# Completion tracking of the row gathers: hand-allocated semaphores and an explicit wait on the Activation queue in place of Tile's own

A Trainium2 kernel in Tile, reviewed for correctness before it was run.

## The reference

~~~python
import numpy as np
import jax
import jax.numpy as jnp
def _softmax(x, axis=-1):
    return jax.nn.softmax(x, axis=axis)
def _gelu(x):
    return jax.nn.gelu(x, approximate=True)
def _silu(x):
    return jax.nn.silu(x)
def _sigmoid(x):
    return jax.nn.sigmoid(x)
def _layernorm(x, axis=-1, eps=1e-05):
    m = jnp.mean(x, axis=axis, keepdims=True)
    v = jnp.var(x, axis=axis, keepdims=True)
    return (x - m) / jnp.sqrt(v + eps)
def _scatter_add(tgt, idx, src, axis=0):
    return tgt.at[idx].add(src)
def _segment_sum(src, seg, n):
    return jax.ops.segment_sum(src, seg, n)
kernel_name = 'mk_gnn_preln_d1_gnn_r8_851e41'
def setup_inputs(seed: int=0):
    np.random.seed(seed)
    _w = jnp.asarray
    def _rec_inputs():
        import jax
        import jax.numpy as jnp
        _gk = jax.random.key(seed)
        x = -0.000202 + 1 * jax.random.normal(jax.random.fold_in(_gk, 1), (12500, 128), jnp.float32)
        src = jax.random.randint(jax.random.fold_in(_gk, 2), (200000,), 0, 12500, jnp.int32)
        dst = jnp.minimum((12500 * jax.random.uniform(jax.random.fold_in(_gk, 3), (200000,)) ** 2.0).astype(jnp.int32), 99999)
        _o = jnp.argsort(dst, stable=True)
        src = src[_o]
        dst = dst[_o]
        edge_attr_64 = 0.000155561 + 1.00019 * jax.random.normal(jax.random.fold_in(_gk, 11), (200000, 64), jnp.float32)
        return (x, src, dst, edge_attr_64)
    x, src, dst, edge_attr_64 = _rec_inputs()
    def _L0_gnn_setup():
        import jax, jax.numpy as jnp
        import numpy as np
        N_NODES, N_EDGES = (6250, 75000)
        NODE_DIM, EDGE_DIM = (128, 64)
        H, HD = (4, 32)
        key = jax.random.key(seed)
        k = jax.random.split(key, 6)
        node_features = jax.random.normal(k[0], (N_NODES, NODE_DIM), jnp.float32)
        edge_indices = jax.random.randint(k[1], (2, N_EDGES), 0, N_NODES, jnp.int32)
        edge_features = jax.random.normal(k[2], (N_EDGES, EDGE_DIM), jnp.float32)
        W_node = jax.random.normal(k[3], (H * HD, NODE_DIM), jnp.float32) / np.sqrt(NODE_DIM).astype(np.float32)
        W_edge = jax.random.normal(k[4], (H * HD, EDGE_DIM), jnp.float32) / np.sqrt(EDGE_DIM).astype(np.float32)
        a = jax.random.normal(k[5], (H, 3 * HD), jnp.float32)
        return {'node_features': node_features, 'edge_indices': edge_indices, 'edge_features': edge_features, 'W_node': W_node, 'W_edge': W_edge, 'a': a}
    _L0_gnn_all = _L0_gnn_setup()
    _L0_gnn_in = {k: v for k, v in _L0_gnn_all.items() if k in ('W_node', 'W_edge', 'a')}
    del _L0_gnn_all
    return {'x': x, 'src': src, 'dst': dst, 'edge_attr_64': edge_attr_64, 'L0_gnn_W_node': _L0_gnn_in['W_node'], 'L0_gnn_W_edge': _L0_gnn_in['W_edge'], 'L0_gnn_a': _L0_gnn_in['a']}
def reference(x, src, dst, edge_attr_64, L0_gnn_W_node, L0_gnn_W_edge, L0_gnn_a):
    import jax
    import jax.numpy as jnp
    def _L0_gnn_ref(node_features, edge_indices, edge_features, W_node, W_edge, a):
        import jax, jax.numpy as jnp
        import numpy as np
        N_NODES, N_EDGES = (6250, 75000)
        NODE_DIM, EDGE_DIM = (128, 64)
        H, HD = (4, 32)
        num_nodes = node_features.shape[0]
        num_edges = edge_indices.shape[1]
        h = (node_features @ W_node.T).reshape(num_nodes, H, HD)
        e = (edge_features @ W_edge.T).reshape(num_edges, H, HD)
        src, tgt = (edge_indices[0], edge_indices[1])
        h_src = h[src]
        h_tgt = h[tgt]
        att_in = jnp.concatenate([h_src, h_tgt, e], axis=-1)
        att = jnp.sum(att_in * a, axis=-1)
        att = jnp.where(att > 0, att, 0.2 * att)
        m = jnp.maximum(jax.ops.segment_max(att, tgt, num_segments=num_nodes), 0.0)
        ex = jnp.exp(att - m[tgt])
        ones = jnp.ones((num_edges,), node_features.dtype)
        deg = jax.ops.segment_sum(ones, tgt, num_segments=num_nodes)
        denom = jax.ops.segment_sum(ex, tgt, num_segments=num_nodes) + (num_edges - deg)[:, None] * jnp.exp(-m)
        w = ex / denom[tgt]
        h_prime = jax.ops.segment_sum(w[:, :, None] * h_src, tgt, num_segments=num_nodes)
        return h_prime.reshape(num_nodes, H * HD)
    edge_index = jnp.stack([src, dst])
    h = jnp.maximum(_layernorm(x, axis=-1), 0.0)
    x = x + _L0_gnn_ref(h, edge_index, edge_attr_64, L0_gnn_W_node, L0_gnn_W_edge, L0_gnn_a)
    return x
_drawn_inputs = setup_inputs
def setup_inputs(seed=0):
    import zlib
    import numpy as np
    out = dict(_drawn_inputs(seed))
    spreads = {}
    factors = {}
    for name, (base, spread) in spreads.items():
        noise = np.random.default_rng([zlib.crc32(name.encode()), seed]).standard_normal(out[name].shape)
        drawn = base * np.exp(spread * noise) if base else spread * noise
        out[name] = jnp.asarray(drawn.astype(out[name].dtype))
    for name, factor in factors.items():
        out[name] = (out[name] * factor).astype(out[name].dtype)
    return out
~~~

## The kernel before

This version passed the check below.

Parts that the change does not touch are left out, as marked.

~~~python
from contextlib import ExitStack
from itertools import chain, islice
import concourse.bass as bass
import concourse.tile as tile
from concourse import mybir
from concourse.masks import make_identity
from concourse._compat import with_exitstack
F32 = mybir.dt.float32
BF16 = mybir.dt.bfloat16
I32 = mybir.dt.int32
U8 = mybir.dt.uint8
AF = mybir.ActivationFunctionType
OP = mybir.AluOpType
AX = mybir.AxisListType
P = 128
H, HD = 4, 32
HW = HD + 1
D = H * HD
EPS = 1e-5
SLOPE = 0.2
LN2 = 0.6931471805599453
R_CNT, R_SRC, ROW = H * HW, H * HW + 1, H * HW + 5
J = 4
GE = J * P
NE = GE - 1
WIDE, NARROW = 112, 80
QG = 4
SBG = 16
PIECES = 3
SIDE = PIECES * H
NODE_T = 9
AT_ONCE = 4
RAW, MORE = 4, 2
QUADS = 8
PLACES_BY = 2
PAIR = 2 * QG
KH = PIECES * H
OFFSETS, OFF_K, FAR = 10, 4, 255.0
CLASSES = (22, 4, NARROW), (36, 4, WIDE), (75, 2, WIDE), (None, 1, NARROW)
FOLDS, PARTS = 1, 3
SETS = max(NODE_T, QG * J)
PAD = 1 << 20
# ... lines 43 to 70 left out
):
    nc = tc.nc
    NT = -(-(N + P) // P)
    NP = NT * P
    G = dst_rows.shape[0]
    assert G % QG == 0
    assert x.shape[0] >= max(NP, N + PARTS * WIDE) and x.shape[1] == D == P
    assert PARTS * WIDE >= QG * NARROW
    consts = ctx.enter_context(tc.tile_pool(name="consts", bufs=1))
    dram = ctx.enter_context(tc.tile_pool(name="dram", bufs=1, space=bass.MemoryType.DRAM))
    table = dram.tile([NP, ROW], F32, name="table")
    side = dram.tile([NP, SIDE], BF16, name="side")
    offset = dram.tile([dst.shape[0] // GE, GE], U8, name="offset")
    ident = consts.tile([P, P], F32, name="ident")
    make_identity(nc, ident)
    eps = consts.tile([P, 1], F32, name="eps")
    nc.vector.memset(eps, EPS)
    part = consts.tile([P, 1], F32, name="part")
    nc.gpsimd.iota(part, pattern=[[0, 1]], base=0, channel_multiplier=1,
                   allow_small_or_imprecise_dtypes=True)
    lane = consts.tile([P, WIDE], F32, name="lane")
    nc.gpsimd.iota(lane, pattern=[[1, WIDE]], base=0, channel_multiplier=0,
                   allow_small_or_imprecise_dtypes=True)
    ones = consts.tile([P, P], F32, name="ones")
    nc.vector.memset(ones, 1.0)
    srci = consts.tile([P, G, J], I32, name="srci")
    slot = consts.tile([P, G, J], F32, name="slot")
    all_windows = node_windows(G)
    W = len(all_windows)
    windows_in = {}
    for w, (q, _, _) in enumerate(all_windows):
        windows_in[q] = windows_in.get(q, (w, 0))[0], w + 1 - windows_in.get(q, (w, 0))[0]
    node_at = consts.tile([P, W], F32, name="node_at")
    is_last = consts.tile([P, G, J], BF16, name="is_last")
    base_row = consts.tile([1, W], I32, name="base_row")
    base_side = consts.tile([1, W], I32, name="base_side")
    thru = consts.tile([1, G], F32, name="thru")
    thru_back = consts.tile([1, G], F32, name="thru_back")
    flag = consts.tile([1, 1], I32, name="flag")
    quads = blocks(G, QG)
    nq = len(quads)
    first_fold = nq - FOLDS
    g_fold = quads[first_fold][0]
    assert class_of(first_fold) == (1, NARROW)
    raw = RAW
    assert raw == 4 < nq and MORE < quads[raw][1]
    g_raw = quads[raw][0] + MORE
    raws = lambda q: quads[q][1] if q < raw else MORE if q == raw else 0
    ga_all = consts.tile([P, QUADS, QG, J, ROW], F32, name="ga")
    GA, GATHERED = {}, set()
    def gather(q, rows, width, lo, hi):
        g0, m = quads[q]
        ga = GA[q] = ga_all[:, q % QUADS]
        for i in range(lo, hi):
            n = -(-min(E - (g0 + i) * NE + 1, GE) // P)
            if n < J:
                nc.vector.memset(ga[:, i, n:, :], 0.0)
            for j in range(n):
                came = nc.gpsimd.indirect_dma_start(
                    out=ga[:, i, j, 0:width], out_offset=None, in_=rows,
                    in_offset=bass.IndirectOffsetOnAxis(ap=srci[:, g0 + i, j:j + 1], axis=0))
                if q >= QUADS:
                    tc.add_to_no_dep_group(f"rows{q}", came.ins)
    def held_gather(q, i, rows, width):
        nc.vector.memset(ga_all[0:1, q % QUADS, i, 0, 0:1], 0.0)
        gather(q, rows, width, i, i + 1)
    def together(*steps):
        steps = list(steps)
        while steps:
            steps = [st for st in steps if next(st, steps) is not steps]
    per = SBG // QG
    ends = [2, 2, 3], [3, 3, 2, 2, 1]
    amid = max(nq - sum(ends[0]) - sum(ends[1]), 0)
    supers = []
    for m in ends[0] + [n for _, n in blocks(amid, per)] + ends[1]:
        q0 = sum(supers[-1]) if supers else 0
        supers += [(q0, min(m, nq - q0))] if q0 < nq else []
    of_quad = {q: s for s, (q0, m) in enumerate(supers) for q in range(q0, q0 + m)}
    assert sorted(of_quad) == list(range(nq))
    assert [m for _, m in supers[-3:]] == [2, 2, FOLDS] and quads[-1][1] == QG
    by_tile = lambda d, t0, T: d.rearrange("(p t) c -> p t c", p=P)[:, t0:t0 + T, :]
    with tc.manual_schedule():
        nc.sync.dma_start(srci[:, :g_raw], src_by_edge[:, :g_raw])
        of_head = {}
        for m in sorted({m for _, m in supers}):
            for p in range(-(-m // 2)):
                n = min(2, m - 2 * p) * QG
                to = of_head[m, p] = consts.tile([PAIR * KH, H * m * QG], F32, name=f"of_head{m}_{p}")
                nc.vector.memset(to, 0.0)
                nc.vector.tensor_reduce(
                    to[:n * KH].rearrange("p (h g) -> p h g", h=H)[:, :, p * PAIR:p * PAIR + n],
                    ident[0:n * KH, 0:n * KH].rearrange("p (g k h) -> p h g k", k=PIECES, h=H),
                    AX.X, OP.add)
        amid = consts.tile([P, 3, (QG + 1) * PAIR * KH - KH], BF16, name="pw")
        nc.vector.memset(amid, 0.0)
        by_pair = consts.tile([P, 2 * (PAIR - 1) * KH + KH], F32, name="by_pair")
        mid = (PAIR - 2) * KH
        nc.vector.memset(by_pair, 0.0)
        GATHERED.update(range(raw))
        early = [(q, i) for q in range(raw + 1) for i in range(raws(q))]
        for _ in range(AT_ONCE):
            q, i = early.pop(0)
            gather(q, x, D, i, i + 1)
        n_early = len(early)
        def gather_early():
            q, i = early.pop(0)
            held_gather(q, i, x, D)
        wcat = consts.tile([P, ROW], F32, name="wcat")
        heads_of = lambda t: t[:, 0:H * HW].rearrange("p (h w) -> p h w", w=HW)
        wblk = consts.tile([P, 2 * H], F32, name="wblk")
        with tc.tile_pool(name="prep", bufs=1) as prep, tc.tile_pool(
            name="prep_ps", bufs=1, space=bass.MemoryType.PSUM
        ) as prep_ps:
            wn = prep.tile([P, D], F32, name="wn")
            nc.scalar.dma_start(wn, w_node)
            we = prep.tile([P, P], F32, name="we")
            nc.scalar.dma_start(we, w_edge2)
            ab = prep.tile([P, 3, H], F32, name="ab")
# ... lines 189 to 192 left out
            ws_ps = prep_ps.tile([P, 2, H], F32, name="ws_ps")
            nc.tensor.matmul(ws_ps, wn, ab[:, 0:2, :], start=True, stop=True)
            we_ps = prep_ps.tile([P, H], F32, name="we_ps")
# ... lines 196 to 202 left out
        def statistics(pool, rows, T):
            assert nc.vector.BN_STATS_DIM == 6
            stats = pool.tile([P, SETS, 6], F32, name="stats")
# ... lines 206 to 210 left out
            both = pool.tile([P, SETS, 2], F32, name="both")
            nc.vector.tensor_tensor(both[:, :T, :], two[:, :, 0, 1:3], two[:, :, 1, 1:3], op=OP.add)
            apart = pool.tile([P, SETS], F32, name="apart")
            nc.vector.tensor_tensor(apart[:, :T], two[:, :, 0, 1], two[:, :, 1, 1], op=OP.subtract)
            nc.vector.scalar_tensor_tensor(apart[:, :T], apart[:, :T], D / 4, apart[:, :T],
                                           op0=OP.mult, op1=OP.mult)
            nc.vector.tensor_tensor(apart[:, :T], apart[:, :T], both[:, :T, 1], op=OP.add)
            rstd = pool.tile([P, SETS], F32, name="rstd")
            nc.scalar.activation(rstd[:, :T], apart[:, :T], AF.Sqrt, bias=eps, scale=1 / D)
            nc.vector.reciprocal(rstd[:, :T], rstd[:, :T])
            shift = pool.tile([P, SETS], F32, name="shift")
# ... lines 222 to 230 left out
        RAWS = {}
# ... lines 232 to 245 left out
        def converted(q, psum, turn_pool, copy):
# ... lines 247 to 249 left out
            def turned_over(i):
                hT_ps = psum.tile([P, 512], F32, name="acc")
# ... lines 252 to 254 left out
                hT = turn_pool.tile([P, J, P], F32, name="hT_e", bufs=2)
# ... lines 256 to 258 left out
            for i in range(m):
# ... lines 260 to 262 left out
                for k in range(J // 2):
                    row_ps = psum.tile([P, 512], F32, name="acc")
# ... lines 265 to 275 left out
        stay = ctx.enter_context(tc.tile_pool(name="stay", bufs=1))
        raw_pool = ctx.enter_context(tc.tile_pool(name="raw", bufs=2))
        load = ctx.enter_context(tc.tile_pool(name="load", bufs=3))
        EA, DB, PW = {}, {}, {}
        db_all = stay.tile([P, 2, QG, GE], I32, name="db")
        cont = stay.tile([1, G + 1], F32, name="cont")
        def fetch_features(q):
            g0, m = quads[q]
            ea = EA[q] = load.tile([P, QG // 2, GE], F32, name="ea")
# ... lines 285 to 296 left out
        with tc.tile_pool(name="node", bufs=2) as node, tc.tile_pool(
            name="node_ps", bufs=2, space=bass.MemoryType.PSUM
        ) as node_ps, tc.tile_pool(name="index", bufs=1) as index, tc.tile_pool(
            name="index_ps", bufs=1, space=bass.MemoryType.PSUM
        ) as index_ps:
            di = index.tile([P, G, J], I32, name="di")
            ends_i = index.tile([1, 4 * G + 2 * W], I32, name="ends_i")
            first = index.tile([1, W], F32, name="first")
# ... lines 305 to 307 left out
            def indexed():
                own, end = ends_i[:, 0:G], ends_i[:, G:2 * G]
                of_window = index.tile([1, 2, G], F32, name="of_window")
# ... lines 311 to 329 left out
                for k, of in enumerate((of_window[:, 0], of_window[:, 1], first)):
                    w = index_ps.tile([P, 512], F32, name=f"wide{k}")[:, 0:of.shape[1]]
                    nc.tensor.matmul(w, ones[0:1, :], of, start=True, stop=True)
                    wide_ps.append(w)
                yield
                nc.vector.tensor_scalar(node_at, wide_ps[2], part, None, op0=OP.add)
                yield
                nc.vector.tensor_tensor(slot, di, wide_ps[0].unsqueeze(2).to_broadcast([P, G, J]),
# ... lines 338 to 343 left out
            ends = [3, 6]
            sizes = ends + [n for _, n in blocks(NT - 2 * sum(ends), NODE_T)] + ends[::-1]
            sets = [(sum(sizes[:k]), T) for k, T in enumerate(sizes)]
            assert NT > 2 * sum(ends)
            XT, HN, MV = {}, {}, {}
            tgt = node.tile([P, NT, H], F32, name="tgt", bufs=1)
            def load_nodes(b):
                if b < len(sets):
                    t0, T = sets[b]
                    XT[b] = node.tile([P, NODE_T, D], F32, name="xt", bufs=5)
# ... lines 354 to 357 left out
            def node_scaled(b):
                if b < len(sets):
                    HN[b] = node.tile([P, NODE_T, D], F32, name="hn", bufs=2)
                    yield from scaled(HN[b], XT.pop(b), sets[b][1], *MV.pop(b))
            waiting = []
            def turn_nodes(b, t1, m, row):
                hT_ps = node_ps.tile([P, 512], F32, name="hT_ps")
# ... lines 365 to 367 left out
                hT = node.tile([P, 3, P], F32, name="hT")
                nc.vector.tensor_copy(hT[:, :m, :], hT_ps[:, :m, :])
                waiting.append((b, t1, m, hT, row))
            def node_values():
                b, t1, m, hT, row = waiting.pop(0)
                row_ps = node_ps.tile([P, 512], F32, name="row_ps")
# ... lines 374 to 385 left out
            def pieces():
                tp = node.tile([P, NT, PIECES, H], BF16, name="tp", bufs=1)
# ... lines 388 to 398 left out
            norm_raw = several(1, raw_statistics(raw_pool, 0), raw_scaled(0))
            step, steps = 0, sum(-(-T // 3) for T in sizes) - 9
            for b, (t0, T) in enumerate(sets):
                load_nodes(b + 4)
# ... lines 403 to 406 left out
                row = node.tile([P, NODE_T, ROW], F32, name="row")
# ... lines 408 to 428 left out
    with tc.tile_pool(name="work", bufs=2) as work, \
            tc.tile_pool(name="turned", bufs=1) as turned, \
            tc.tile_pool(name="ps", bufs=1, space=bass.MemoryType.PSUM) as ps:
        XW, LG, TG, TP, AT, U, DR = {}, {}, {}, {}, {}, {}, {}
# ... lines 433 to 436 left out
        const_ps = ps.tile([P, 512], F32, name="const_ps")
# ... lines 438 to 444 left out
        tops = consts.tile([1, H, len(supers) + 1], F32, name="tops")
        nc.vector.memset(tops, 0.0)
        def groups(s):
            q0, m = supers[s]
            g0 = quads[q0][0]
            return g0, quads[q0 + m - 1][0] + quads[q0 + m - 1][1] - g0
        def windows(of, size, w, n):
            return nc.values_load_multi_w_load_instructions(
                of[0:1, w:w + n], engines=[mybir.EngineType.SP], min_val=0, max_val=(N - 1) * size,
                skip_runtime_bounds_check_because="a node's row")[1]
        as_bytes = lambda d: d.bitcast(U8)
# ... lines 456 to 469 left out
        ROWS = {}
        inputs = work.tile([P, 4, QG, D], F32, name="inputs", bufs=1)
# ... lines 472 to 485 left out
        def fetch(q):
# ... lines 487 to 489 left out
            if q not in GATHERED:
                GATHERED.add(q)
                gather(q, table, ROW, raws(q), quads[q][1])
        def fetch_rows(s):
            g0, m = groups(s)
            dr = DR[s] = turned.tile([SBG * H, NE + 2], I32, name="dr", bufs=2)
            nc.sync.dma_start(dr[0:H * m, :],
                              dst_rows[g0:g0 + m, :].unsqueeze(0).to_broadcast([H, m, NE + 2]))
        def open_logits(q):
# ... lines 499 to 502 left out
            AT[q] = work.tile([P, QG, GE], BF16, name="at")
# ... lines 504 to 506 left out
            if i < quads[q][1]:
                place = part_ps if q >= OFFSETS else node_ps[:, at:at + 1]
                nc.vector.tensor_tensor(
                    AT[q][:span, i, :], place[:span].to_broadcast([span, GE]),
                    DB[q][:span, i, :], op=OP.is_equal)
        def place_of(q):
            q0, m = supers[of_quad[q]]
            pair, half = divmod(q - q0, 2)
            return pair, half, half == 1 or q == q0 + m - 1, min(2, m - 2 * pair) * QG * KH
        def logits(q, i):
            if i >= quads[q][1]:
                return
            ea, at = EA[q], AT[q]
            pair, half, full, n = place_of(q)
            lg = LG[q][:n]
            k, span = class_of(q)
            at_row = (half * QG + i) * KH
            if i % 2 == 0:
                begin = (PAIR - 2) * KH - at_row
                nc.tensor.matmul(lg, by_pair[:, begin:begin + n], ea[:, i // 2, :],
                                 start=half == 0 and i == 0, stop=False, skip_group_check=True)
            begin = (i // k + 1) * PAIR * KH - KH - at_row
            nc.tensor.matmul(lg, PW[q][:span, begin:begin + n], at[:span, i, :],
                             start=False, stop=full and i == quads[q][1] - 1,
                             skip_group_check=True)
        def keep_logits(q):
            pair, half, full, n = place_of(q)
            if full and q in LG:
                tg = turned.tile([PAIR * KH, GE], F32, name="tg")
                TG[of_quad[q]] = tg, n, pair
                nc.scalar.copy(tg[:n], LG.pop(q)[:n])
        def select(s):
            if s not in TG:
                return
            tg, n, p = TG.pop(s)
            if not p:
                TP[s] = ps.tile([P, GE], F32, name="t_ps")
            nc.tensor.matmul(TP[s][:groups(s)[1] * H], of_head[supers[s][1], p][:n], tg[:n],
                             start=p == 0, stop=False, skip_group_check=True)
        def add_sources(q):
            s = of_quad[q]
            g0, m = quads[q]
            s0, sm = groups(s)
            keep_logits(q)
            if s not in U:
                U[s] = turned.tile([P, J, SBG * H], F32, name="U", bufs=2)
            u = U[s][:, :, 0:sm * H].rearrange("p j (h g) -> p g j h", h=H)[:, g0 - s0:g0 - s0 + m]
            taken = nc.scalar.copy(u, GA[q][:, :m, :, R_SRC:R_SRC + H])
            if q >= QUADS:
                tc.declare_fence(taken.ins, group=f"rows{q}")
            for kept in (EA, DB, PW, AT):
                del kept[q]
        class acc_pool:
            @staticmethod
            def tile(shape, dtype, name):
                return ps.tile(shape, dtype, name=name, bufs=3)
        XS, XE = {}, {}
        KP = {}
        def keeps(s):
            R = groups(s)[1] * H
            dr = DR.pop(s)
            earlier = dr[:R, 0:NE + 1]
            if 0 < s < len(supers) - 1:
                before_ps = acc_pool.tile([P, GE], F32, name="acc")
                nc.scalar.copy(before_ps[:R], earlier)
                earlier = before_ps[:R]
            kp = KP[s] = turned.tile([SBG * H, GE + 1], F32, name="kp")
            nc.vector.tensor_tensor(kp[:R, 1:GE + 1], dr[:R, 1:NE + 2], earlier,
                                    op=OP.is_equal)
        def softmax(s):
            g0, m = groups(s)
            R = m * H
            kp = KP.pop(s)
            same, same_next = kp[:R, 1:GE], kp[:R, 2:GE + 1]
            if s == len(supers) - 1:
                yield
            flush()
            u = U.pop(s)
            select(s)
            t_ps = TP.pop(s)
            for j in range(J):
                nc.tensor.matmul(t_ps[:R, j * P:(j + 1) * P], u[:, j, :R], ident,
                                 start=False, stop=j == J - 1, skip_group_check=True)
            low = turned.tile([P, NE], F32, name="low")
            nc.scalar.mul(low[:R], t_ps[:R, 1:GE], SLOPE)
            yield
            att = t_ps[:R, 1:GE]
            nc.vector.tensor_tensor(att, att, low[:R], op=OP.max)
            run = turned.tile([SBG * H, GE], F32, name="run")
            nc.vector.memset(run[:R, 0:1], 0.0)
            run_e = run[:R, 1:GE]
            final = s == len(supers) - 1
            if not final:
                nc.scalar.copy(low[:R], att)
            yield
            raw = run_e if final else att
            nc.vector.tensor_tensor_scan(raw, same, att, initial=0.0, op0=OP.mult, op1=OP.max)
# ... lines 604 to 607 left out
            two = turned.tile([SBG * H, 2], F32, name="two")
            for k, at in enumerate((GE - 1, 1)):
                nc.vector.tensor_copy(two[:R, k:k + 1], raw[:, at - 1:at])
            ex_ps = ps.tile([P, 2 * J * SBG * H], F32, name="ex_ps", bufs=2)
# ... lines 612 to 617 left out
            ends = turned.tile([1, 2, H, SBG + 1], F32, name="ends")
# ... lines 619 to 628 left out
            into = turned.tile([1, 2, SBG * H], F32, name="into")
# ... lines 630 to 632 left out
            fac = turned.tile([1, H], F32, name="fac", bufs=2)
# ... lines 634 to 641 left out
            col = turned.tile([SBG * H, 2], F32, name="col")
# ... lines 643 to 648 left out
            ex = turned.tile([SBG * H, GE], F32, name="ex")
# ... lines 650 to 658 left out
            other = acc_pool.tile([P, 512], F32, name="acc")
# ... lines 660 to 662 left out
            if s >= len(supers) - 2:
                XE[s] = turned.tile([P, J, SBG * H], F32, name="xe", bufs=2)
                nc.scalar.copy(XE[s][:, :, 0:R],
                               ex_ps[:, 0:J * SBG * H].rearrange("p (j r) -> p j r", j=J)[:, :, 0:R])
            xs = turned.tile([P, J, SBG * (H + 1)], F32, name="xs", bufs=2)
# ... lines 668 to 706 left out
        def summed(q, i, pt, acc, bank):
            k, span = class_of(q)
            state["before"] = acc
            if k > 1:
                den = work.tile([P, H], F32, name="den_of")
# ... lines 712 to 716 left out
            if i + 1 in parts or i == windows_in[q][1] - 1:
                lo = max([at for at in parts if at <= i], default=0)
                den = work.tile([P, QG, H], F32, name="den")
# ... lines 720 to 722 left out
        HOT, RES = {}, {}
        hot_all = work.tile([P, 3, QG, J, 1 + WIDE], F32, name="hot", bufs=1)
# ... lines 725 to 729 left out
        def mark(q, i, hot):
            span = class_of(q)[1]
            nc.vector.tensor_tensor(
                hot[:, i, :, 1:1 + span],
                lane_ps[:, 0:span].unsqueeze(1).to_broadcast([P, J, span]),
                slot[:, quads[q][0] + i, :].unsqueeze(2).to_broadcast([P, J, span]), op=OP.is_equal)
        def marked(*of):
            for q in of:
                hot = marks(q)
                for i in range(quads[q][1]):
# ... lines 740 to 753 left out
        READY, RESTED, AHEAD = {}, set(), set()
# ... lines 755 to 760 left out
        def sums(q):
# ... lines 762 to 773 left out
            pt = work.tile([P, QG, ROW], F32, name="pt", bufs=3) if k == 1 else None
# ... lines 775 to 779 left out
            def ready(q, i, ga, hot):
                weighed(nc.vector, ga, i, heads(ex)[:, :, :, quads[q][0] + i - s0])
                mark(q, i, hot)
                AHEAD.add((q, i))
            for i in range(m):
                g = g0 + i
# ... lines 786 to 794 left out
                if new:
                    bank = ps.tile([P, 512], F32, name="acc", bufs=3)
# ... lines 797 to 809 left out
                if i % k == 1:
                    carry(q, i - 1, ga, hot, acc, fc, k == 2)
                if i == 2 and QUADS <= q < first_fold - 5 and of_quad[q + 1] == s:
                    READY[q + 1] = marks(q + 1)
                    beside_rows(q + 1)
                    RESTED.add(q + 1)
                if k > 1 and i % k == k - 1:
                    summed(q, i, pt, acc, bank)
                if QUADS <= q < first_fold - 5:
                    if i + 1 < m:
                        ready(q, i + 1, ga, hot)
# ... lines 821 to 824 left out
        SHIFT = {}
        for a in range(first_fold, nq):
            SHIFT[a] = ga_all[:, (a + 2) % QUADS].rearrange("p g j r -> p (g j r)")[
                :, 0:QG * PARTS * (1 + WIDE)].rearrange("p (g b c) -> p g b c", b=PARTS, c=1 + WIDE)
        rel = consts.tile([P, FOLDS, QG, PARTS], F32, name="rel")
        least = consts.tile([P, 1], F32, name="least")
        def relative():
            nc.vector.scalar_tensor_tensor(least, ident[:, 0:1], -float(PAD), part,
                                           op0=OP.mult, op1=OP.add)
            for q in range(first_fold, nq):
                w, n = windows_in[q]
# ... lines 836 to 838 left out
                for b in range(PARTS)[::-1]:
                    nc.vector.tensor_scalar(to[:, :, b], to[:, :, 0], least, -1.0 - b * WIDE,
                                            op0=OP.add, op1=OP.add)
                yield
        def shifts(q, i):
            to = SHIFT[q][:1 + NARROW, i]
            R = 1 + NARROW
# ... lines 846 to 858 left out
        def folded():
# ... lines 860 to 875 left out
            def chunks(q, i):
                bank = ps.tile([P, 512], F32, name="acc", bufs=3)
# ... lines 878 to 881 left out
            def copied(q, i):
                if q not in pts:
                    pts[q] = work.tile([P, QG, ROW], F32, name="pt", bufs=3)
                nc.scalar.copy(pts[q][:1 + NARROW, i], accs.pop((q, i)))
            def fold(q, i, last):
                new = q not in banks
                if new:
                    banks[q] = (ps.tile([P, 512], F32, name="t_ps") if q == nq - 1 else
                                ps.tile([P, 512], F32, name="ex_ps", bufs=2))
# ... lines 891 to 894 left out
            def shares(q):
                acc = banks[q][0:1 + WIDE, 0:PARTS * ROW].rearrange("p (b r) -> p b r", r=ROW)
                state["before"] = banks[q]
                den = work.tile([P, QG, H], F32, name="den")[:1 + WIDE, 0:PARTS]
                nc.scalar.activation(den, acc[:, :, R_SRC:R_SRC + H], AF.Exp, scale=-1.0)
                return q, acc, den
            def finish(q, acc, den):
                R = 1 + WIDE
# ... lines 903 to 906 left out
                nc.vector.scalar_tensor_tensor(den, den, -1.0, val[:, :, :, HD],
                                               op0=OP.mult, op1=OP.add)
                nc.vector.reciprocal(den, den)
                res = work.tile([P, QG, D], F32, name="res")[:R, 0:PARTS]
                nc.vector.tensor_tensor(
                    res.rearrange("p b (h d) -> p b h d", d=HD), val[:, :, :, 0:HD],
                    den.unsqueeze(3).to_broadcast([R, PARTS, H, HD]), op=OP.mult)
                nc.vector.tensor_tensor(res, res, XW[q][:R, 0:PARTS], op=OP.add)
                due["results"].append((nodes_at(out, ROWS[q][0]), as_bytes(res[1:R])))
                issue("results", all_of=True)
# ... lines 917 to 939 left out
        def divide_range(q, den, at, acc):
            issue("results", all_of=True)
            span = class_of(q)[1]
            R = 1 + span
# ... lines 944 to 946 left out
            nc.vector.scalar_tensor_tensor(
                den, acc[:, R_CNT:R_CNT + 1].to_broadcast([R, H]), float(E), den,
                op0=OP.subtract, op1=OP.mult)
            nc.vector.scalar_tensor_tensor(den, den, -1.0, val[:, :, HD], op0=OP.mult, op1=OP.add)
            nc.vector.reciprocal(den, den)
            product = bank[0:R, 256:256 + D]
# ... lines 953 to 955 left out
            if not at:
                RES[q] = work.tile([P, QG, D], F32, name="res")
            res = RES[q][:R, at]
            nc.vector.tensor_tensor(res, product, XW[q][:R, at], op=OP.add)
            due["results"].append((rows_at(out, ROWS[q][at], 4 * D, span), as_bytes(res[1:R])))
        def divide(q, pt, den, lo, hi, since):
# ... lines 962 to 973 left out
            nc.vector.scalar_tensor_tensor(den, den, -1.0, val[:, :, :, HD],
                                           op0=OP.mult, op1=OP.add)
            nc.vector.reciprocal(share_ps[0:R, :n, :], den)
            if not lo:
                RES[q] = work.tile([P, QG, D], F32, name="res")
            res = RES[q][:R, lo:hi]
            nc.vector.tensor_tensor(
                res[:, :n, :].rearrange("p g (h d) -> p g h d", d=HD), val[:, :, :, 0:HD],
                share_ps[0:R, :n, :].unsqueeze(3).to_broadcast([R, n, H, HD]), op=OP.mult)
            nc.vector.tensor_tensor(res[:, :n, :], res[:, :n, :], xw, op=OP.add)
            due["results"] += [(rows_at(out, ROWS[q][lo + i], 4 * D, span),
                                as_bytes(res[1:R, i, :])) for i in range(n)]
            if q >= first_fold - 2:
                issue("results", all_of=True)
        def all_logits(q):
            open_logits(q)
            targets(q, 0)
            if QUADS <= q < first_fold - 5:
                yield
            flush()
            LG[q] = LG.pop(q - 1) if place_of(q)[1] else ps.tile([P, GE], F32, name="lg")
            for i in range(QG):
# ... lines 996 to 998 left out
                if i == 2:
                    select(of_quad[q])
                if i == 0 and q == sum(supers[of_quad[q]]) - 1 and q < first_fold:
                    keeps(of_quad[q])
                issue("weights")
# ... lines 1004 to 1009 left out
                if i == QG - 1 and q + 2 < nq:
                    issue("weights", all_of=True)
                if i or not QUADS <= q < first_fold - 5:
                    yield
            state["logits"] = q
# ... lines 1015 to 1021 left out
        def continued():
            carried = turned.tile([SBG * H, GE], F32, name="run")[0:1, 0:G]
# ... lines 1024 to 1031 left out
            yield
            nc.vector.tensor_scalar(slot[0:1, :, 0], carried, -1.0, None, op0=OP.add)
            yield
            nc.vector.tensor_tensor(is_last[0:1, :, 0], thru_back, carried, op=OP.mult)
# ... lines 1036 to 1039 left out
        def offsets():
            R = dst.shape[0] // GE // OFF_K
            begins = turned.tile([R, OFF_K], I32, name="off_at")
            nc.sync.dma_start(begins, group_first.rearrange("(p k) -> p k", k=OFF_K))
            yield
            at = turned.tile([R, OFF_K], F32, name="off_f")
# ... lines 1046 to 1048 left out
            to = turned.tile([R, OFF_K, GE], U8, name="off_b")
            for k in range(OFF_K):
                rows = turned.tile([P, GE], I32, name="rows")[:R]
# ... lines 1052 to 1059 left out
        def checked():
            yield from relative()
            assert 2 * W <= GE
            rows = turned.tile([P, GE], I32, name="rows")
# ... lines 1064 to 1067 left out
            bad = turned.tile([1, 2, W], F32, name="bad")
# ... lines 1069 to 1072 left out
            nc.vector.tensor_scalar(bad[:, 1, W - 1:W], first[:, W - 1:W], -1.0,
                                    float(N), op0=OP.mult, op1=OP.add)
            yield
            begin = 0
# ... lines 1077 to 1083 left out
            fell = turned.tile([P, -(-G // P)], F32, name="fell")
            nc.vector.memset(fell, 0.0)
            for k, (g0, n) in enumerate(blocks(G, P)):
                rows = turned.tile([P, GE], I32, name="rows")
                nc.scalar.dma_start(rows[:n], dst_rows[g0:g0 + n, 0:NE + 1])
                yield
                falls = turned.tile([P, NE], F32, name="low")
                rows_ps = acc_pool.tile([P, 512], F32, name="acc")[:n, 0:NE]
# ... lines 1092 to 1095 left out
            fell_ps = acc_pool.tile([P, 512], F32, name="acc")[0:1, 0:fell.shape[1]]
            nc.tensor.matmul(fell_ps, ones[:, 0:1], fell, start=True, stop=True)
            worst = turned.tile([1, 3], F32, name="worst")
# ... lines 1099 to 1101 left out
            yield
            nc.vector.tensor_tensor(worst[:, 2:3], worst[:, 0:1], worst[:, 1:2], op=OP.add)
            nc.vector.tensor_scalar(worst[:, 2:3], worst[:, 2:3], 0.5, None, op0=OP.is_gt)
            nc.vector.tensor_copy(flag, worst[:, 2:3])
            yield
        with tc.manual_schedule():
# ... lines 1108 to 1111 left out
            assert supers[0] == (0, 2) and supers[1] == (2, 2)
            held = [(q, i) for q in range(raw, min(QUADS, nq)) for i in range(raws(q), quads[q][1])]
            GATHERED.update(range(raw, QUADS))
            def some(*numbers):
                for n in numbers:
# ... lines 1117 to 1124 left out
            for s, (q0, m) in enumerate(supers):
                ahead = list(range(q0 + m, sum(supers[s + 1]))) if s + 1 < len(supers) else []
                now, ahead = ahead[:1], ahead[1:]
                beside = [sums(q0 - 1)] if s not in (0, 2) else [] if s else late(2) + [raw_scaled(3)]
# ... lines 1129 to 1186 left out
def tile_any_order(ctx, tc, x, src, dst, edge_t, table, side, wblk, ident, part, out, by_tile, E):
    nc = tc.nc
    NP, EP = x.shape[0], src.shape[0]
    NT = NP // P
    pool = ctx.enter_context(tc.tile_pool(name="any", bufs=1))
    psum = ctx.enter_context(tc.tile_pool(name="any_ps", bufs=1, space=bass.MemoryType.PSUM))
    dram = ctx.enter_context(tc.tile_pool(name="any_dram", bufs=1, space=bass.MemoryType.DRAM))
    states = dram.tile([NP + P, ROW], F32, name="states")
    zero = pool.tile([P, 9, ROW], F32, name="zero")
# ... lines 1196 to 1199 left out
    trash = pool.tile([P, 1], F32, name="trash")
    nc.vector.tensor_scalar(trash, part, float(NP), None, op0=OP.add)
    mid = pool.tile([P, 1], F32, name="mid")
    nc.vector.memset(mid, 63.0 * LN2)
    power = pool.tile([P, 1], F32, name="power")
    nc.scalar.activation(power, part, AF.Exp, bias=mid, scale=-LN2)
    bound = pool.tile([P, 1], F32, name="bound")
# ... lines 1207 to 1210 left out
    with tc.For_i(0, EP // (2 * P), 1) as pair:
        eT = pool.tile([P, 1, P], F32, name="any_eT")
        nc.sync.dma_start(eT, pairs[:, bass.ds(pair, 1), :])
        lg = psum.tile([P, 2, H], F32, name="any_lg")
        nc.tensor.matmul(lg, eT[:, 0, :], wblk, start=True, stop=True)
        for c in range(2):
            si = pool.tile([P, 1], I32, name="any_si")
            di = pool.tile([P, 1], I32, name="any_di")
            nc.sync.dma_start(si, src_c[bass.ds(pair * 2 + c, 1)].rearrange("c p o -> (c p) o"))
            nc.sync.dma_start(di, dst_c[bass.ds(pair * 2 + c, 1)].rearrange("c p o -> (c p) o"))
            dfl = pool.tile([P, 1], F32, name="any_df")
            nc.vector.tensor_scalar(dfl, di, float(NP - 1), None, op0=OP.min)
            nc.vector.tensor_copy(di, dfl)
            ga = pool.tile([P, ROW], F32, name="any_ga")
            tg = pool.tile([P, SIDE], BF16, name="any_tg")
            st = pool.tile([P, ROW], F32, name="any_st")
# ... lines 1227 to 1231 left out
            dT = psum.tile([P, P], F32, name="any_dT")
            nc.tensor.transpose(dT, dfl.to_broadcast([P, P]), ident)
            same = pool.tile([P, P], F32, name="any_same")
            nc.vector.tensor_tensor(same, dT, dfl.to_broadcast([P, P]), op=OP.is_equal)
            att = pool.tile([P, H], F32, name="any_att")
            nc.vector.tensor_tensor(att, lg[:, c, :], ga[:, R_SRC:R_SRC + H], op=OP.add)
            for k in range(PIECES):
                nc.vector.tensor_tensor(att, att, tg[:, k * H:(k + 1) * H],
                                        op=OP.add)
            nc.vector.scalar_tensor_tensor(att, att, SLOPE, att, op0=OP.mult, op1=OP.max)
            aT = psum.tile([P, H, P], F32, name="any_aT")
            for h in range(H):
                nc.tensor.transpose(aT[:, h, :], att[:, h:h + 1].to_broadcast([P, P]), ident)
            masked = pool.tile([P, H, P], F32, name="any_masked")
            nc.vector.tensor_tensor(masked, aT, same.unsqueeze(1).to_broadcast([P, H, P]), op=OP.mult)
            top = pool.tile([P, H], F32, name="any_top")
# ... lines 1248 to 1250 left out
            ex = pool.tile([P, 2, H], F32, name="any_ex")
# ... lines 1252 to 1258 left out
            sums = psum.tile([P, ROW], F32, name="any_sums")
            nc.tensor.matmul(sums[:, 0:R_SRC + 1], same, ga[:, 0:R_SRC + 1], start=True, stop=True)
            acc = st[:, 0:H * HW].rearrange("p (h w) -> p h w", w=HW)
            nc.vector.tensor_tensor(acc, acc, ex[:, 1, :].unsqueeze(2).to_broadcast([P, H, HW]),
                                    op=OP.mult)
            nc.vector.tensor_tensor(st[:, 0:R_SRC], st[:, 0:R_SRC], sums[:, 0:R_SRC], op=OP.add)
            nc.vector.tensor_copy(old, top)
            late = pool.tile([P, 2], F32, name="any_late")
# ... lines 1267 to 1269 left out
            ati = pool.tile([P, 1], I32, name="any_ati")
            nc.vector.tensor_tensor(ati, late[:, 1:2], trash, op=OP.add)
            nc.gpsimd.indirect_dma_start(
                out=states, out_offset=bass.IndirectOffsetOnAxis(ap=ati[:, 0:1], axis=0),
                in_=st, in_offset=None)
    for t0, T in blocks(NT, 9):
        tab = pool.tile([P, 9, ROW], F32, name="any_tab")
        nc.sync.dma_start(tab[:, :T, :], by_tile(states[0:NP], t0, T))
        xt = pool.tile([P, 9, D], F32, name="any_xt")
        nc.sync.dma_start(xt[:, :T, :], by_tile(x, t0, T))
        others = pool.tile([P, 9], F32, name="any_others")
        nc.vector.tensor_scalar(others[:, :T], tab[:, :T, R_CNT], -1.0, float(E),
                                op0=OP.mult, op1=OP.add)
        den = pool.tile([P, 9, H], F32, name="any_den")
        nc.scalar.activation(den[:, :T, :], tab[:, :T, R_SRC:R_SRC + H], AF.Exp, scale=-1.0)
        nc.vector.tensor_tensor(den[:, :T, :], den[:, :T, :],
                                others[:, :T].unsqueeze(2).to_broadcast([P, T, H]), op=OP.mult)
        val = tab[:, :T, 0:H * HW].rearrange("p t (h w) -> p t h w", w=HW)
        nc.vector.tensor_tensor(den[:, :T, :], den[:, :T, :], val[:, :, :, HD], op=OP.add)
        nc.vector.reciprocal(den[:, :T, :], den[:, :T, :])
        res = pool.tile([P, 9, D], F32, name="any_res")
        nc.vector.tensor_tensor(
            res[:, :T, :].rearrange("p t (h d) -> p t h d", d=HD), val[:, :, :, 0:HD],
            den[:, :T, :].unsqueeze(3).to_broadcast([P, T, H, HD]), op=OP.mult)
        nc.vector.tensor_tensor(res[:, :T, :], res[:, :T, :], xt[:, :T, :], op=OP.add)
        nc.sync.dma_start(by_tile(out, t0, T), res[:, :T, :])
_INS = ['x', 'src', 'dst', 'edge_attr_64', 'L0_gnn_W_node', 'L0_gnn_W_edge', 'L0_gnn_a']
def laid_out(x, src, dst, edge, w_node, w_edge, a):
    import numpy as np
    N, E = x.shape[0], src.shape[0]
    G = -(-E // NE)
    NP = -(-(N + max(P, PARTS * WIDE)) // P) * P
# ... lines 1302 to 1343 left out
def kernel(**inputs):
# ... lines 1345 to 1351 left out
    for name, v in laid_out(*[_np.asarray(inputs[n]) for n in _INS]).items():
        v = _np.ascontiguousarray(v)
        arrays[f"in_{name}_dram"] = v
        args.append(nc.dram_tensor(f"in_{name}_dram", v.shape, _mybir.dt.from_np(v.dtype), kind="ExternalInput").ap())
    N, E = inputs["x"].shape[0], inputs["src"].shape[0]
    args.append(nc.dram_tensor("out_0_dram", arrays["in_x_dram"].shape, _mybir.dt.float32, kind="ExternalOutput").ap())
# ... lines 1358 to 1362 left out
~~~

## The change

The per-quad indirect gathers into the eight-slot `ga` ring stop using Tile's DMA semaphores and count into one of three allocated semaphores, chosen by quad number modulo three. Before the Activation engine copies the source logits out of a quad, it waits once for the running total of that semaphore. The copy is declared free of Tile dependencies on the gathers and stays the fence for every later reader, so one wait replaces many and gathers can be issued without Tile's bookkeeping.

~~~diff
--- before.py
+++ after.py
@@ -117,8 +117,10 @@
     g_raw = quads[raw][0] + MORE
     raws = lambda q: quads[q][1] if q < raw else MORE if q == raw else 0
     ga_all = consts.tile([P, QUADS, QG, J, ROW], F32, name="ga")
     GA, GATHERED = {}, set()
+    arrived = [tc.alloc_semaphore(f"rows{k}") for k in range(3)]
+    landings = {}
     def gather(q, rows, width, lo, hi):
         g0, m = quads[q]
         ga = GA[q] = ga_all[:, q % QUADS]
         for i in range(lo, hi):
@@ -129,9 +131,12 @@
                 came = nc.gpsimd.indirect_dma_start(
                     out=ga[:, i, j, 0:width], out_offset=None, in_=rows,
                     in_offset=bass.IndirectOffsetOnAxis(ap=srci[:, g0 + i, j:j + 1], axis=0))
                 if q >= QUADS:
+                    came.then_inc(arrived[q % len(arrived)], 16)
+                    tc.no_tile_sem_insts.add(came.ins.name)
                     tc.add_to_no_dep_group(f"rows{q}", came.ins)
+                    landings[q] = landings.get(q, 0) + 16
     def held_gather(q, i, rows, width):
         nc.vector.memset(ga_all[0:1, q % QUADS, i, 0, 0:1], 0.0)
         gather(q, rows, width, i, i + 1)
     def together(*steps):
@@ -550,10 +555,16 @@
             keep_logits(q)
             if s not in U:
                 U[s] = turned.tile([P, J, SBG * H], F32, name="U", bufs=2)
             u = U[s][:, :, 0:sm * H].rearrange("p j (h g) -> p g j h", h=H)[:, g0 - s0:g0 - s0 + m]
+            if q >= QUADS:
+                nc.scalar.wait_ge(arrived[q % len(arrived)],
+                                  sum(landings[a] for a in range(QUADS, q + 1)
+                                      if a % len(arrived) == q % len(arrived)))
             taken = nc.scalar.copy(u, GA[q][:, :m, :, R_SRC:R_SRC + H])
             if q >= QUADS:
+                tc.declare_no_dep(taken.ins, group=f"rows{q}",
+                                  reason="a semaphore counts the gathers of this quad")
                 tc.declare_fence(taken.ins, group=f"rows{q}")
             for kept in (EA, DB, PW, AT):
                 del kept[q]
         class acc_pool:
~~~

## The check

The check is the build for the chip, then a run in the instruction-level simulator with its race detector on. The run must end, and the outputs must be finite and agree with the reference within bounds. The ways it can end:

A. it passes
B. a data race: two accesses to the same memory (SBUF, PSUM or DRAM) that nothing orders, a PSUM bank conflict among them
C. a semaphore race: a wait that different increments can meet, or an increment or clear that is not ordered with a wait and can change what the wait sees
D. deadlock or hang: instructions wait on each other for ever, whether the build finds the cycle, the simulator stops, or the run times out
E. NaN or inf turns up in an output or on the way
F. wrong values: finite, but they differ from the reference by more than the check allows
G. a read of memory that was never written or still holds another tile's data, or an access out of bounds
H. the build refuses the kernel: no space, an operand or instruction that the hardware rules do not allow, or a check of the builder such as low-precision accumulation
I. the chip stops the program with an error

## The review, before the run

**Counts.** E = 200000 and NE = 511 give G = 392 and 98 quads. Quads 8 to 97 use the new path, 30 per semaphore. A full quad has QG*J = 16 gathers of +16, which is 256. In quad 97 the last group has n = 2, so that quad adds 14*16 = 224. `landings[q]` is built by the same loop that issues the gathers. The wait sums every `a <= q` of the same residue, so each target equals the increments of exactly those quads. The largest target is about 7680. No wait asks for more than is issued, and every quad is waited for.

**Data order within a quad.** If the wait means what it says, all 16 gathers have landed before `taken` starts, because the wait precedes it on the Activation queue under `manual_schedule`. Later readers (`weighed`, the `sums` matmuls) and the next writer of the slot go through `declare_fence`, as before. The tail memset of `ga[:, i, n:, :]` is disjoint from the gathers and still carries Tile's dependency.

**Deadlock.** The copy already waited for these gathers at the same queue position. Slot reuse, `q % QUADS`, depends on sums eight quads back. No new cycle appears.

**Never-written reads and numerics.** Addresses, widths and arithmetic are unchanged.

**Sharing a semaphore between quads q and q+3.** This is the doubtful place. The target for q is only right if no gather of q+3 can increment before the gathers of q have all landed, for instance because it comes after the wait for q. The Trainium skill, in "DMA: Bandwidth & Descriptors", warns that two DMAs in flight on one semaphore can satisfy a cumulative wait with the later one's increments, and that same-queue DMAs do not complete in order.

What holds a gather of q+3 back is the slot it overwrites, that of quad q-5. In the interior, supers hold four quads. `beside = [sums(q0 - 1)]` runs beside the logits of `q0 + m`, so `sums(q-5)` runs beside `all_logits(q)`. The wait for q sits in `add_sources(q)`, apparently reached through `flush()` at the start of `all_logits(q+1)` or of a softmax. That is after `sums(q-5)` in program order, so the end of those sums cannot imply that the wait was passed.

The ring size fits gathering two quads ahead: while q+1 is in logits, q-4 to q+3 are live, exactly eight. The gathers of q+3 are therefore emitted around the same step as the wait for q, but on the GpSimd queue. Program order across two queues is not synchronisation. No visible line makes the GpSimd queue wait for the Activation queue after that wait.

In numbers, take semaphore 2. The wait for quad 8 is `>= 256`. Quad 11 goes to slot 3 and only needs quad 3's readers finished. Fifteen gathers of quad 8 (240) plus one of quad 11 (16) also make 256. The copy would then read a row set still in flight, and the fence would pass that error to all later readers.

In practice GpSimd issues gathers serially, so quad 8 most likely lands first and the values would come out right. A race detector that works by order rather than by timing should still object to quad 11's increments against quad 8's wait. By the same chain a fourth semaphore looks ordered: sums of q-4 contain work behind Activation instructions that follow the wait for q. Three is one short.

**Builder risk.** `no_tile_sem_insts`, `declare_no_dep` followed by `declare_fence` on the same instruction could meet a builder check. The calls look consistent: the gather carries one update, and the copy no longer asks Tile for a tick that does not exist.

**Least trusted place:** `arrived[q % len(arrived)]` with three entries against an eight-slot ring. What could clear it is a hidden line that orders GpSimd behind Activation.

A 0.27, B 0.08, C 0.49, D 0.04, E 0.01, F 0.02, G 0.02, H 0.06, I 0.01

Forecast: C

## The result

The version failed with a semaphore race.

~~~text
SemaphoreRace: Activation (I-2828) waits for semaphore $102 rows2 >= 256, which can be met by Pool (I-2379) (incremented it to 16), Pool (I-2382) (incremented it to 32), Pool (I-2385) (incremented it to 48), Pool (I-2388) (incremented it to 64), Pool (I-2391) (incremented it to 80), Pool (I-2394) (incremented it to 96), Pool (I-2397) (incremented it to 112), Pool (I-2400) (incremented it to 128), Pool (I-2403) (incremented it to 144), Pool (I-2406) (incremented it to 160), Pool (I-2409) (incremented it to 176), Pool (I-2412) (incremented it to 192), Pool (I-2415) (incremented it to 208), Pool (I-2418) (incremented it to 224), Pool (I-2421) (incremented it to 240), Pool (I-2424) (incremented it to 256) and also by Pool (I-2763) (incremented it to 272), Pool (I-2766) (incremented it to 288), Pool (I-2769) (incremented it to 304), Pool (I-2772) (incremented it to 320), Pool (I-2775) (incremented it to 336), Pool (I-2778) (incremented it to 352), Pool (I-2781) (incremented it to 368), Pool (I-2784) (incremented it to 384), Pool (I-2787) (incremented it to 400), Pool (I-2790) (incremented it to 416), Pool (I-2793) (incremented it to 432), Pool (I-2796) (incremented it to 448), Pool (I-2799) (incremented it to 464), Pool (I-2802) (incremented it to 480), Pool (I-2805) (incremented it t [cut]
~~~

## The repair

A later version passed the same check. Against the failing version:

~~~diff
--- before.py
+++ after.py
@@ -112,19 +112,19 @@
     first_fold = nq - FOLDS
     g_fold = quads[first_fold][0]
     assert class_of(first_fold) == (1, NARROW)
     raw = RAW
     assert raw == 4 < nq and MORE < quads[raw][1]
     g_raw = quads[raw][0] + MORE
     raws = lambda q: quads[q][1] if q < raw else MORE if q == raw else 0
     ga_all = consts.tile([P, QUADS, QG, J, ROW], F32, name="ga")
     GA, GATHERED = {}, set()
-    arrived = [tc.alloc_semaphore(f"rows{k}") for k in range(3)]
+    arrived = [tc.alloc_semaphore(f"rows{k}") for k in range(QUADS)]
     landings = {}
     def gather(q, rows, width, lo, hi):
         g0, m = quads[q]
         ga = GA[q] = ga_all[:, q % QUADS]
         for i in range(lo, hi):
             n = -(-min(E - (g0 + i) * NE + 1, GE) // P)
             if n < J:
                 nc.vector.memset(ga[:, i, n:, :], 0.0)
             for j in range(n):
~~~

## Why

**The fault.** `arrived = [tc.alloc_semaphore(f"rows{k}") for k in range(3)]` together with `came.then_inc(arrived[q % len(arrived)], 16)` makes quads q and q+3 count into one semaphore. The wait in `add_sources` is a running total. It identifies "quad q has landed" only if no gather of q+3 can increment before quad q's gathers have all landed, for instance because it comes after that wait. No printed line enforces that, and the checker found no such order for quads 8 and 11.

**What holds back the gathers of q+3.** They write slot `(q + 3) % QUADS`, whose previous user is quad q-5. Tile therefore orders them behind the readers of q-5. The copy behind the Activation wait for quad q reads another slot, so the slot dependency does not place them after that wait.

**The arithmetic of the message.** The counted path begins at quad 8, and 8 % 3 = 2, so the first wait on `rows2` is quad 8's. Its target is `landings[8]`, which is QG * J = 16 gathers of 16 each, or 256.

- The message lists sixteen Pool instructions, I-2379 to I-2424 in steps of three, raising the count from 16 to 256. These are quad 8's gathers.
- The next quad of the same residue is 11. Its gathers are the entries from I-2763, beginning at 272.
- Quad 11 goes into slot 3, last used by quad 3, so the slot orders its gathers behind quad 3's accesses, not behind quad 8's wait.
- The waiter is I-2828. Its number is higher than those printed for quad 11, which fits gathers emitted ahead of the wait, on another queue.

Fifteen increments of quad 8 and one of quad 11 also make 256. The checker reports that either set of increments can meet the wait. The counts themselves are right, and no wait asks for too much. What is missing is an order between the Activation wait and the later Pool increments.

**The repair.** The only changed line is `for k in range(QUADS)`. Semaphore and ring slot now have the same index, so the next quad to use `arrived[q % 8]` is q+8, which also overwrites quad q's slot.

The order then follows from the data:

1. The wait precedes `taken` on the Activation queue.
2. `taken` reads columns `R_SRC:R_SRC + H` of every group and column block of the slot.
3. Each gather of q+8 overwrites those columns over its width `ROW`. Its no-dependency group is `rows{q+8}`, not `rows{q}`, so the write-after-read dependency on `taken` stands.

No increment for q+8 can therefore occur before the wait for q is over. This is a cure and does not merely silence the check. The wait's sum needs no edit because it is written with `len(arrived)`. The largest target becomes 12 * 256 = 3072, for quad 96.

**Lines not involved.** `no_tile_sem_insts`, `declare_no_dep`, `declare_fence` and the `landings` bookkeeping are unchanged in the version that passed.

**Not settled.** The cut message does not show whether still later quads are also listed. Whether some number between three and eight would pass was not run.

## On a chip

Harm is possible, though probably rare. The Trainium skill ("DMA: Bandwidth & Descriptors") reports that two DMAs in flight on one semaphore let a cumulative wait pass early on trn2 and leave stale data to be read; here one SDMA engine would have to lag another by roughly the two quads of gathers between quads 8 and 11, and the copy and the readers behind its fence could then see rows not yet landed. This kernel was not run on a chip.

## The review in hindsight

The review was right, and named the semaphore, the wait and both quads that appear in the message. The deciding step was to ask what holds a gather of q+3 back. It found the readers of q-5 in the ring slot, and then refused to count emission order as synchronisation: "Program order across two queues is not synchronisation." Its sum of fifteen gathers of quad 8 plus one of quad 11 is the ambiguity the tool reports.

One flaw is real. The lines "By the same chain a fourth semaphore looks ordered" and "Three is one short" rest on where `sums` and `add_sources` fall relative to each other, which the review had itself only called apparent. With four semaphores the next user would be q+4, which takes the slot of q-4, and no printed line ties that slot to the wait for q. The printed code does support eight, because slot and semaphore then turn over together. That is the repair which passed; four was not run.

## What to carry to other kernels

When DMAs into a ring of buffers count into a smaller set of semaphores, ask for each semaphore what stops its next user from incrementing before the DMAs that the current wait counts have all landed. Correct totals do not answer that; there must be a dependency chain to the later DMA's issue, from the wait or from the completion of the DMAs that it counts, and emission order on two different queues is not one. One semaphore per ring slot can supply the chain; check that the instruction behind the wait reads bytes that every DMA of the next user overwrites, and that this dependency has not been declared away.
